# A change to a kernel

A Trainium2 kernel in raw Bass. Each change is traced through the code before it is run; then its result is given, and at the end why.

## The inputs

The reference program's inputs, by name, type and shape:

~~~text
x: float32 [8192, 128]
adj: float32 [8192, 8192]
L0_gnn_W: float32 [128, 128]
L0_ffn_gate_w: float32 [128, 8]
L0_ffn_gate_b: float32 [8]
L0_ffn_W1: float32 [8, 128, 256]
L0_ffn_b1: float32 [8, 256]
L0_ffn_W2: float32 [8, 256, 128]
L0_ffn_b2: float32 [8, 128]
L1_gnn_weight: float32 [256, 128]
L1_gnn_bias: float32 [128]
L1_ffn_Wg: float32 [128, 8]
L1_ffn_bg: float32 [8]
L1_ffn_W1: float32 [8, 128, 256]
L1_ffn_b1: float32 [8, 256]
L1_ffn_W2: float32 [8, 256, 128]
L1_ffn_b2: float32 [8, 128]
~~~

## The kernel

This version passes the check below. Parts that the changes do not touch are left out, as marked.

~~~python
from contextlib import ExitStack
import numpy as np
import concourse.bass as bass
from concourse import mybir
F32 = mybir.dt.float32
F32R = mybir.dt.float32r
ALU = mybir.AluOpType
ACT = mybir.ActivationFunctionType
AX = mybir.AxisListType
P = 128
N = 8192
D = 128
E = 8
H = 256
TOPK = 2
PW = 1024
NP = N // PW
JB = N // P
TT = PW // P
CH = 512
CT = CH // P
NC = PW // CH
RING = 4
WIDE = 2 * RING
WT = 2 * E * H // PW
UNITS = NC * E
LEAD = 3
LN_EPS = 1e-5
ROW_TILES = NP * TT * 8
def schedule(kind, tiles=JB, lead=0):
    at = {}
    def put(pos, *what):
        at.setdefault(pos, []).append(what)
    def front(s, c):
        put(s - 1, "own_sum", 1, c)
        put(s + 2, "own_turn", 1, c)
        put(s + 4, "graph_out", 1, c)
        put(s + 6, "moments", 1, c)
        put(s + 8, "normalise", 1, c)
        put(s + 10, "turn", 1, c)
        put(s + 12, "gate", 1, c)
        put(s + 14, "softmax", 1, c)
        put(s + 16, "choose", 1, c)
        put(s + 18, "weights_turn", 1, c)
    def units(s, spacing, back, c):
        for e in range(E):
            put(s + spacing * e, "unit", back, c, e)
            put(s + spacing * (e + 1), "second", back, c, e)
# ... lines 49 to 84 left out
        for k in range(tiles):
            if slots[k] == pos:
                yield ("tile", JB - tiles + k)
        if pos < JB - 1:
            yield from at.get(pos - (lead if tiles else 0), ())
        elif pos == JB - 1:
            for late in range(pos - (lead if tiles else 0), JB):
                yield from at.get(late, ())
def ahead(tiles):
    return LEAD * JB // max(tiles, 1) if tiles else 0
ORDER = ("unit", "second", "save", "add")
CLOSE = RING - 1
AFTER = {CLOSE: (("close", 0), ("saved", 0)), 7: (("degrees", 0), ("next1", 0)), 15: (("next2", 0),),
         17: (("next_hi", 0),), 23: (("next3", 0), ("next1", 1)), 31: (("next2", 1),), 33: (("next_hi", 1),),
         39: (("next3", 1), ("low_out", 0)), 43: (("low_out", 1),), 47: (("low_add", 0),), 51: (("low_add", 1),)}
def row_pass(p):
    rows = [[("row", t, c) for c in range(p, NP)] for t in range(TT)]
    cols = [[("col", jb) for jb in range(t * p, (t + 1) * p)] for t in range(TT)]
    if p == 1:
        return sum(rows, []) + sum(cols, [])
    return sum((r + c for r, c in zip(rows, cols)), [])
def index(G, jb):
    if isinstance(G, int) and G < NP:
        return LOW + sum(JB - q * TT for q in range(G)) + jb - G * TT
    return G * JB + jb
LOW = sum(p * TT for p in range(NP))
class Steps:
    def __init__(self, eng, sem):
        self.eng, self.sem, self.done, self.shift = eng, sem, 0, None
    def loop(self, var, first, per, times):
        self.shift, self.start, self.per, self.times = (var - first) * per, self.done, per, times
    def end_loop(self):
        assert self.done == self.start + self.per, (self.done - self.start, self.per)
        self.done, self.shift = self.start + self.per * self.times, None
    def wait(self, ins):
        ins.then_inc(self.sem, 1)
        self.done += 1
        self.eng.wait_ge(self.sem, self.done if self.shift is None else self.shift + self.done)
def two_layers(nc, x, adj_rows, adj_cols, w_gnn0, w_gnn1_own, w_gnn1_agg, bias_gnn1, w_experts,
               b1, b2, w_gate, b_gate, ident_in, select_in, below_in, out):
    ctx = ExitStack()
    with ctx:
        def sb(name, shape, dt=F32):
            return ctx.enter_context(nc.sbuf_tensor(name, shape, dt))
        def sem(name):
            return ctx.enter_context(nc.semaphore(name))
# ... lines 131 to 134 left out
        a_hi = sb("a_hi", [P, RING, PW], F32R)
        a_lo = sb("a_lo", [P, RING, PW], F32R)
        with nc.sbuf_tensor("early", [P, WIDE - RING, PW], F32) as early:
            pass
        w_hi = sb("w_hi", [P, WT, PW], F32R)
        w_lo = sb("w_lo", [P, WT, PW], F32R)
        xn = sb("xn", [P, TT, D])
        xt_hi = sb("xt_hi", [P, NC, CH], F32R)
        xt_lo = sb("xt_lo", [P, NC, CH], F32R)
# ... lines 144 to 156 left out
        ident = sb("ident", [P, P])
# ... lines 158 to 164 left out
        ones = sb("ones", [P, 1], F32R)
# ... lines 166 to 170 left out
        deg = sb("deg", [P, TT])
# ... lines 172 to 188 left out
        acc = ctx.enter_context(nc.psum_tensor("acc", [P, NC, CH], F32))
        hid = ctx.enter_context(nc.psum_tensor("hid", [P, 2, CH], F32))
        cwb = ctx.enter_context(nc.psum_tensor("cwb", [P, CH], F32))
        yps = ctx.enter_context(nc.psum_tensor("yps", [P, CH], F32))
        mix = ctx.enter_context(nc.psum_tensor("mix", [P, NC, CH], F32))
        consts_in = sem("consts_in")
        x_in = sem("x_in")
        landed = [sem(f"landed{i}") for i in range(WIDE)]
        consts_hi = sem("consts_hi")
        consts_lo = sem("consts_lo")
        row_sum_act = sem("row_sum_act")
        row_sum_dve = sem("row_sum_dve")
        w_hi_made = sem("w_hi_made")
        w_lo_made = sem("w_lo_made")
        a_hi_made = sem("a_hi_made")
        a_lo_made = sem("a_lo_made")
        a_used = sem("a_used")
        y_made = sem("y_made")
        y_hi_made = sem("y_hi_made")
        y_lo_made = sem("y_lo_made")
        acc_saved = sem("acc_saved")
        xn_made = sem("xn_made")
        xt_psum = sem("xt_psum")
        xt_hi_made = sem("xt_hi_made")
        xt_lo_made = sem("xt_lo_made")
# ... lines 214 to 237 left out
        deg_made = sem("deg_made")
        deg_rooted = sem("deg_rooted")
# ... lines 240 to 248 left out
        LATER = NP - 1
        def turns(G, layer, again, c):
            return G * NC + c if layer == 0 else NC * NP + (G - NP) * 2 * NC + 2 * c + again
        def tile_use(G, jb):
            before = ROW_TILES * RING // WIDE + WT - LOW
            return (before + index(G, jb)) // RING if isinstance(G, int) \
                else G * (JB // RING) + (before + jb) // RING
        def panel(t, G, layer, n=TT, first=0):
            if isinstance(G, int):
                a = (G - layer * NP) * TT + first
                return t[:, a:a + n]
            return t[:, bass.ds((G - layer * NP) * TT + first, n)]
        passes = [row_pass(p) for p in range(NP)]
        summed = {}
        for p in range(NP):
            for what, *n in passes[p]:
                if what == "row":
                    k = len(summed)
                    summed[(p, *n)] = (k % 2 == 0, k // 2 + 1)
        def wait_freed(eng, p, item):
            what, *n = item
            if what == "col":
                eng.wait_ge(a_lo_made, index_low(p, n[0]) + 1)
            else:
                by_act, count = summed[(p, *n)]
                eng.wait_ge(row_sum_act if by_act else row_sum_dve, count)
        def wide(k):
            s = k % WIDE
            return raw[:, s] if s < RING else early[:, s - RING]
        def index_low(p, jb):
            return sum(q * TT for q in range(p)) + jb
        block = ctx.enter_context(nc.Block())
        @block.sync
        def _(sp):
            sp.dma_start(xs[:], x).then_inc(x_in, 16)
            for t, src in consts:
                sp.dma_start(t[:], src).then_inc(consts_in, 16)
            for p in range(NP):
                for k, (what, *n) in enumerate(passes[p]):
# ... lines 288 to 290 left out
                    src = adj_rows[p * TT + n[0], n[1]] if what == "row" else adj_cols[p, n[0]]
                    sp.dma_start(wide(k), src).then_inc(landed[k % WIDE], 16)
            def weight_tiles(layer):
                for i in range(WT):
                    if layer == 0:
                        wait_freed(sp, NP - 1, passes[NP - 1][i - WIDE])
                    else:
                        sp.wait_ge(a_lo_made, (NP + 1) * JB - RING + i + 1)
                    sp.dma_start(raw[:, i], w_experts[layer, i]).then_inc(landed[i], 16)
            def col_tiles(G, layer, skip=0):
                for jb in range((G * TT if layer == 0 else 0), JB):
                    if jb >= skip:
                        sp.wait_ge(a_lo_made, index(G, jb) - RING + 1)
                    src = adj_cols[G - layer * NP, jb] if isinstance(G, int) else \
                        adj_cols[bass.ds(G - layer * NP, 1), jb].rearrange("o p n -> (o p) n")
                    sp.dma_start(raw[:, jb % RING], src).then_inc(landed[jb % RING], 16)
            weight_tiles(0)
            sp.wait_ge(w_lo_made, WT)
# ... lines 309 to 323 left out
        def _(pe):
            def three(o, l_hi, l_lo, r_hi, r_lo, start, stop):
                pe.matmul(o, l_hi, r_hi, start=start, stop=False)
                pe.matmul(o, l_hi, r_lo, start=False, stop=False)
                return pe.matmul(o, l_lo, r_hi, start=False, stop=stop)
            def product(jb, first, last):
                s = jb % RING
                for hi_or_lo, left in ((a_hi, y_hi), (a_lo, y_hi), (a_hi, y_lo)):
                    for c in range(NC):
                        mm = pe.matmul(acc[:, c], left[:, jb], hi_or_lo[:, s, c * CH:(c + 1) * CH],
                                       start=(first and hi_or_lo is a_hi and left is y_hi),
                                       stop=(last and left is y_lo))
                mm.then_inc(a_used, 1)
            def low_tile(p, jb):
                if jb == 0 and p > 1:
                    pe.wait_ge(acc_saved, p - 1)
                    pe.wait_ge(deg_made, p)
                if jb % CT == 0:
                    pe.wait_ge(y_lo_made, jb // CT + 1)
                pe.wait_ge(a_lo_made, index_low(p, jb) + 1)
                for part in (a_hi, a_lo):
                    for c in range(NC):
                        pe.matmul(hid[:, c], ones[:].broadcast_to([P, P]), part[:, jb % RING, c * CH:(c + 1) * CH],
                                  start=(jb == 0 and part is a_hi), stop=(jb == p * TT - 1 and part is a_lo))
                product(jb, jb == 0, jb == p * TT - 1)
            def tile(G, layer, jb, first_panel):
                first = jb == (G * TT if layer == 0 else 0)
                if first:
                    pe.wait_ge(acc_saved, G + LATER)
                if first_panel and jb % CT == 0:
                    pe.wait_ge(y_lo_made, layer * NP * NC + jb // CT + 1)
                pe.wait_ge(a_lo_made, index(G, jb) + 1)
                product(jb, first, jb == JB - 1)
            def low_out(n, c):
                pe.wait_ge(acc_saved, n + 1)
                if n > 0:
                    pe.wait_ge(low_added, (n - 1) * NC + c + 1)
                for t in range(CT):
                    mm = pe.matmul(mix[:, c, t * P:(t + 1) * P], acc_s[:, c, t * P:(t + 1) * P], wg0[:],
                                   start=True, stop=True)
                mm.then_inc(graph_psum, 1)
            def bank_free(G, c):
                if isinstance(G, int) and G == 0:
                    pe.wait_ge(low_added, (LATER - 1) * NC + c + 1)
                else:
                    pe.wait_ge(out_added, (G - 1) * NC + c + 1)
            def turn_chunk(G, layer, again, c):
                if layer == 1 and not again:
                    bank_free(G, c)
                pe.wait_ge(xn_made, turns(G, layer, again, c) + 1)
                for t in range(CT):
                    mm = pe.transpose(mix[:, c, t * P:(t + 1) * P], xn[:, c * CT + t], ident[:])
                mm.then_inc(xt_psum, 1)
            def graph_out(G, layer, c):
                pe.wait_ge(acc_saved, G + 1 + LATER)
                if layer == 0:
                    bank_free(G, c)
                if layer == 1:
                    pe.wait_ge(xt_lo_made, turns(G, 1, 0, c) + 1)
                for t in range(CT):
                    o = mix[:, c, t * P:(t + 1) * P]
                    col = slice(t * P, (t + 1) * P)
                    if layer == 1:
                        pe.matmul(o, xt_hi[:, c, col], wg1_own_hi[:], start=True, stop=False)
                        pe.matmul(o, xt_hi[:, c, col], wg1_own_lo[:], start=False, stop=False)
                        pe.matmul(o, xt_lo[:, c, col], wg1_own_hi[:], start=False, stop=False)
                    mm = pe.matmul(o, acc_s[:, c, col], (wg1_agg if layer else wg0)[:],
                                   start=(layer == 0), stop=True)
                mm.then_inc(graph_psum, 1)
            def gates(G, layer, c):
                pe.wait_ge(xt_lo_made, turns(G, layer, layer, c) + 1)
                ge = slice(layer * E, (layer + 1) * E)
                for t in range(CT):
                    col = slice(t * P, (t + 1) * P)
                    mm = three(mix[:, c, t * E:(t + 1) * E], xt_hi[:, c, col], xt_lo[:, c, col],
                               gate_hi[:, ge], gate_lo[:, ge], True, True)
                mm.then_inc(gate_psum, 1)
            def weights_turn(G, c):
                pe.wait_ge(cw_made, G * NC + c + 1)
                for t in range(CT):
                    mm = pe.transpose(mix[0:2 * E, c, t * P:(t + 1) * P], cw_pair[:, t].bitcast(F32), ident[:])
                mm.then_inc(cwt_psum, 1)
            def unit(G, layer, c, e):
                u = G * UNITS + c * E + e
# ... lines 408 to 420 left out
            def second(G, layer, c, e):
# ... lines 422 to 426 left out
                for half in range(2):
# ... lines 428 to 435 left out
                    pe.matmul(yps[:], l_hi, g_lo[:, half], start=False,
                              stop=(e == E - 1 and half == 1)).then_inc(y_done, 1)
            def add(G, c):
                pe.wait_ge(y_saved, G * NC + c + 1)
                for t in range(CT):
                    mm = pe.transpose(mix[:, c, t * P:(t + 1) * P], turn[:, t], ident[:])
                mm.then_inc(out_psum, 1)
            def run(G, kind, layer, e_layer, tiles=JB, first_panel=False):
                for what, *n in schedule(kind, tiles):
                    if what == "tile":
                        tile(G, layer, n[0], first_panel)
                        continue
                    back, c, *e = n
                    if what == "low_out":
                        low_out(LATER - 1, c)
                    if what == "own_turn" and e_layer == 1:
                        turn_chunk(G - back, 1, 0, c)
                    elif what == "graph_out":
                        graph_out(G - back, e_layer, c)
                    elif what == "turn":
                        turn_chunk(G - back, e_layer, e_layer, c)
                    elif what == "gate":
                        gates(G - back, e_layer, c)
                    elif what == "weights_turn":
                        weights_turn(G - back, c)
                    elif what == "unit":
                        unit(G - back, e_layer, c, *e)
                    elif what == "second":
                        second(G - back, e_layer, c, *e)
                    elif what == "add":
                        add(G - back, c)
            pe.wait_ge(consts_lo, 1)
            for p in range(NP):
                for k, (what, *n) in enumerate(passes[p]):
                    if what == "col":
                        low_tile(p, n[0])
                    for stage, c in AFTER.get(k, ()) if p > 1 else ():
                        if stage == "low_out":
                            low_out(p - 2, c)
            run(0, "first", 0, 0, first_panel=True)
            run(1, "second", 0, 0, JB - TT)
            for G in range(2, NP):
                run(G, "steady", 0, 0, JB - G * TT)
            run(NP, "finish", 1, 0, first_panel=True)
            pe.wait_ge(w_lo_made, 2 * WT)
            run(NP + 1, "second", 1, 1)
            with pe.Fori(NP + 2, 2 * NP) as G:
                run(G, "steady", 1, 1)
            run(2 * NP, "finish", 1, 1, tiles=0)
        @block.scalar
        def _(sc):
            def copy(o, i):
                return nc.scalar.activation(o, i, ACT.Copy)
            sc.wait_ge(consts_in, 16 * len(consts))
            copy(select_r[:], select[:])
            for full, hi, _ in splits:
                ins = copy(hi[:], full[:])
            ins.then_inc(consts_hi, 1)
            def next_y(count, p, layer, half):
                sc.wait_ge(y_made, count + 1)
                if isinstance(p, int) and p == NP and half == 0:
                    sc.wait_ge(a_used, NP * JB)
                copy(panel(y_hi, p, layer, CT, half * CT), turn[:]).then_inc(y_hi_made, 1)
            def save_low(n):
                sc.wait_ge(a_used, sum(q * TT for q in range(n + 2)))
                if n > 0:
                    sc.wait_ge(graph_psum, n * NC)
                copy(acc_s[:], acc[:]).then_inc(acc_saved, 1)
            def high(full, s, use, at, used):
                sc.wait_ge(landed[s], (use + 1) * 16)
                if used is not None:
                    sc.wait_ge(a_used, used)
                copy(a_hi[:, at], full).then_inc(a_hi_made, 1)
            for p in range(NP):
                for k, (what, *n) in enumerate(passes[p]):
                    s, use = k % WIDE, (p * JB + k) // WIDE
                    if what == "col":
                        i = index_low(p, n[0])
                        high(wide(k), s, use, i % RING, i - RING + 1 if i >= RING else None)
                    elif summed[(p, *n)][0]:
                        if n[0] == 0 and p > 1:
                            sc.wait_ge(deg_made, p - 1)
                        sc.wait_ge(landed[s], (use + 1) * 16)
                        nc.scalar.activation(wide(k), wide(k), ACT.Copy,
                                             accum_out=sums[:, p % 2, n[0], n[1]:n[1] + 1]).then_inc(row_sum_act, 1)
                    for stage, half in AFTER.get(k, ()):
                        if stage == "saved" and p > 1:
                            save_low(p - 2)
                        elif stage == "next_hi" and p > 0:
                            next_y((p - 1) * NC + half, p - 1, 0, half)
            def weights(layer):
                for i in range(WT):
                    n = ROW_TILES // WIDE if layer == 0 else tile_use(NP + 1, 0)
                    if layer == 0 and i == 0:
                        sc.wait_ge(a_lo_made, LOW)
                        sc.wait_ge(row_sum_dve, len(summed) // 2)
                    sc.wait_ge(landed[i], (n + 1) * 16)
                    copy(w_hi[:, i], raw[:, i]).then_inc(w_hi_made, 1)
            def tile(G, jb, shift):
                high(raw[:, jb % RING], jb % RING, tile_use(G, jb) + shift, jb % RING, index(G, jb) - RING + 1)
            def turned(G, layer, again, c):
                sc.wait_ge(xt_psum, turns(G, layer, again, c) + 1)
                copy(xt_hi[:, c], mix[:, c]).then_inc(xt_hi_made, 1)
            def unit(G, layer, c, e):
                start = isinstance(G, int) and G == 0 and c + e == 0
                for half in range(2):
                    v = (G * UNITS + c * E + e) * 2 + half
                    sc.wait_ge(hid_psum, v + 1)
                    if not start:
                        sc.wait_ge(g_lo_made, v - 1)
                    b = (layer, e * 2 + half)
                    nc.scalar.activation(act[:, half], hid[:, half], ACT.Gelu,
                                         bias=eb1[:, b[0], b[1]:b[1] + 1]).then_inc(gelu_made, 1)
                for half in range(2):
                    v = (G * UNITS + c * E + e) * 2 + half
                    sc.wait_ge(scaled, v + 1)
                    if not start:
                        sc.wait_ge(y_done, v - 1)
                    copy(g_hi[:, half], act[:, half]).then_inc(g_hi_made, 1)
            def save(G, c, nexts):
                sc.wait_ge(y_done, (G * UNITS + (c + 1) * E) * 2)
                if nexts is not None:
                    sc.wait_ge(y_lo_made, nexts)
                if not (isinstance(G, int) and G == 0 and c == 0):
                    sc.wait_ge(out_psum, G * NC + c)
                copy(turn[:].rearrange("p t d -> p (t d)"), yps[:]).then_inc(y_saved, 1)
            def run(G, kind, layer, e_layer, tiles=JB, shift=0):
                nexts = NP * NC if kind == "finish" and tiles else None
                for what, *n in schedule(kind, tiles, ahead(tiles)):
                    if what == "tile":
                        tile(G, n[0], shift)
                        continue
                    back, c, *e = n
                    if what == "acc":
                        sc.wait_ge(a_used, index(G - 1, JB - 1) + 1)
                        if isinstance(G, int) and G == 1:
                            sc.wait_ge(graph_psum, LATER * NC)
                        copy(acc_s[:], acc[:]).then_inc(acc_saved, 1)
                    elif what == "own_turn" and e_layer == 1:
                        turned(G - back, 1, 0, c)
                    elif what == "turn":
                        turned(G - back, e_layer, e_layer, c)
                    elif what == "gate" and e_layer == 0:
                        q = (G - back) * NC + c
                        sc.wait_ge(logits_made, q + 1)
                        nc.scalar.activation(pr[:], lg[:], ACT.Exp).then_inc(exp_made, 1)
                    elif what == "weights_turn":
                        q = (G - back) * NC + c
                        sc.wait_ge(cwt_psum, q + 1)
                        copy(cw_t[:, c], mix[0:2 * E, c]).then_inc(cwt_made, 1)
                    elif what == "unit":
                        unit(G - back, e_layer, c, *e)
                    elif what == "save":
                        save(G - back, c, nexts)
                    elif what == "next2" and kind == "finish":
                        next_y(nexts, back + NP, 1, c)
                        nexts += 1
                    elif what == "next_hi":
                        next_y((NP - 1) * NC + c, NP - 1, 0, c)
                    elif what == "saved":
                        save_low(LATER - 1)
            weights(0)
            run(0, "first", 0, 0)
            run(1, "second", 0, 0, JB - TT)
            for G in range(2, NP):
                run(G, "steady", 0, 0, JB - G * TT)
            run(NP, "finish", 1, 0)
            weights(1)
            run(NP + 1, "second", 1, 1, shift=WT // RING)
            with sc.Fori(NP + 2, 2 * NP) as G:
                run(G, "steady", 1, 1, shift=WT // RING)
            run(2 * NP, "finish", 1, 1, tiles=0)
        @block.gpsimd
        def _(pool):
            def root(t, n, made, done, count):
                pool.wait_ge(made, count + 1)
                nc.gpsimd.tensor_tensor(t[:, 0:n], t[:, 0:n], minus_half[:, 0:n], ALU.pow).then_inc(done, 1)
            def rows_of(p):
                root(deg, TT, deg_made, deg_rooted, p)
                for half in range(NC):
                    root(n_rstd, CT, next_var, next_rstd, p * NC + half)
            def rank_of(q):
                pool.wait_ge(compared, q + 1)
                eq = cmp_eq[:].rearrange("p t a b -> p t (a b)")
                nc.gpsimd.tensor_tensor(eq, eq, below[:].unsqueeze(1).broadcast_to([P, CT, E * E]),
                                        ALU.mult).then_inc(pool_step, 1)
                pool.wait_ge(pool_step, q + 1)
                nc.gpsimd.tensor_tensor(cmp_gt[:], cmp_gt[:], cmp_eq[:], ALU.add).then_inc(rank_made, 1)
            def unit(G, c, e):
                for half in range(2):
                    pool.wait_ge(g_hi_made, (G * UNITS + c * E + e) * 2 + half + 1)
                    nc.gpsimd.tensor_tensor(g_lo[:, half], act[:, half], g_hi[:, half].bitcast(F32),
                                            ALU.subtract).then_inc(g_lo_made, 1)
            def next_low(i):
                pool.wait_ge(y_hi_made, NP * NC + i + 1)
                y = slice(i * CT, (i + 1) * CT)
                nc.gpsimd.tensor_tensor(y_lo[:, y], turn[:], y_hi[:, y].bitcast(F32),
                                        ALU.subtract).then_inc(y_lo_made, 1)
            def run(G, kind, tiles=JB):
                for what, *n in schedule(kind, tiles, ahead(tiles)):
                    if what == "tile":
                        continue
                    back, c, *e = n
                    if what == "moments":
                        root(rstd, CT, token_var, token_rstd, (G - back) * NC + c)
                    elif what == "softmax":
                        rank_of((G - back) * NC + c)
                    elif what == "unit":
                        unit(G - back, c, *e)
                    elif what == "next3" and kind == "finish":
                        next_low(back * NC + c)
                    elif what == "next1" and kind == "finish":
                        root(n_rstd, CT, next_var, next_rstd, NP * NC + back * NC + c)
            nc.gpsimd.memset(minus_half[:], -0.5).then_inc(half_set, 1)
            pool.wait_ge(half_set, 1)
            with pool.Fori(0, NP) as p:
                rows_of(p)
            run(1, "second", JB - TT)
            for G in range(2, NP):
                run(G, "steady", JB - G * TT)
            run(NP, "finish")
            run(NP + 1, "second")
            with pool.Fori(NP + 2, 2 * NP) as G:
                run(G, "steady")
            run(2 * NP, "finish", tiles=0)
        @block.vector
        def _(ve):
            v = nc.vector
            steps = Steps(ve, dve_step)
            steps.wait(v.memset(ones[:].bitcast(F32), 1.0))
            ve.wait_ge(consts_hi, 1)
            for full, hi, lo in splits:
                ins = v.tensor_tensor(lo[:], full[:], hi[:].bitcast(F32), ALU.subtract)
            ins.then_inc(consts_lo, 1)
            ve.wait_ge(x_in, 16)
            def moments(p, layer, first, n, st, m, r, var_sem):
                v.memset(pad[:], 0.0)
                for t in range(n):
                    ins = v.bn_stats(st[:, t], panel(xs, p, layer, 1, first + t).rearrange("p o d -> p (o d)"))
                steps.wait(ins)
                v.memset(pad[:], 0.0)
                for t in range(n):
                    ins = v.bn_aggr(m[:, t], st[:, t])
                steps.wait(ins)
                v.tensor_scalar(r[:, 0:n], m[:, 0:n, 1], LN_EPS, None, ALU.add).then_inc(var_sem, 1)
            def next1(p, layer, half):
                moments(p, layer, half * CT, CT, n_stats, n_mv, n_rstd, next_var)
            def next2(count, p, layer, half, scale):
                ve.wait_ge(next_rstd, count + 1)
                if count > 0:
                    ve.wait_ge(y_lo_made, count)
                if scale:
                    steps.wait(v.tensor_tensor(n_rstd[:], n_rstd[:],
                                               (d_is[:, half * CT + p * TT:half * CT + p * TT + CT] if isinstance(p, int)
                                                else d_is[:, bass.ds(p * TT + half * CT, CT)]), ALU.mult))
                for t in range(CT):
                    ins = v.tensor_scalar(turn[:, t], panel(xs, p, layer, 1, half * CT + t).rearrange("p o d -> p (o d)"),
                                          n_mv[:, t, 0:1], n_rstd[:, t:t + 1], ALU.subtract, ALU.mult)
                ins.then_inc(y_made, 1)
            def next3(count, p, layer, half):
                ve.wait_ge(y_hi_made, count + 1)
                v.tensor_tensor(panel(y_lo, p, layer, CT, half * CT), turn[:],
                                panel(y_hi, p, layer, CT, half * CT).bitcast(F32),
                                ALU.subtract).then_inc(y_lo_made, 1)
            def degrees(p):
                ve.wait_ge(deg_rooted, p + 1)
                scale = d_is[:, p * TT:(p + 1) * TT] if isinstance(p, int) else d_is[:, bass.ds(p * TT, TT)]
                steps.wait(v.tensor_copy(scale, deg[:]))
            def low(full, at, i):
                ve.wait_ge(a_hi_made, i + 1)
                v.tensor_tensor(a_lo[:, at], full, a_hi[:, at].bitcast(F32),
                                ALU.subtract).then_inc(a_lo_made, 1)
            def close(p):
                for mine, done in ((True, row_sum_act), (False, row_sum_dve)):
                    ve.wait_ge(done, max(n for q, (by_act, n) in summed.items() if by_act == mine and q[0] <= p))
                if p > 0:
                    ve.wait_ge(a_used, index_low(p + 1, 0))
                    diag = act[:].rearrange("p c (t n) -> p (c t) n", n=P)
                    steps.wait(v.tensor_tensor(diag, hid[:].rearrange("p c (t n) -> p (c t) n", n=P),
                                               ident[:].unsqueeze(1).broadcast_to([P, TT, P]), ALU.mult))
                    steps.wait(v.tensor_reduce(sums[:, p % 2, :, p - 1], diag, AX.X, ALU.add))
                v.tensor_reduce(deg[:], sums[:, p % 2, :, max(p - 1, 0):], AX.X, ALU.add).then_inc(deg_made, 1)
            def low_out(p, c):
                add_rows(p, c, (p - 1) * NC + c)
                ins = v.memset(pad[:], 0.0)
                ins.then_inc(low_added, 1)
            def add_rows(G, c, count):
                ve.wait_ge(graph_psum, count + 1)
                for t in range(CT):
                    xt = xs[:, G * TT + c * CT + t]
                    col = G * TT + c * CT + t
                    ins = v.scalar_tensor_tensor(xt, mix[:, c, t * P:(t + 1) * P], d_is[:, col:col + 1], xt,
                                                 ALU.mult, ALU.add)
                steps.wait(ins)
            def after(stage, p, half):
                if stage == "degrees":
                    degrees(p)
                elif stage == "next1":
                    next1(p, 0, half)
                elif stage == "next2":
                    next2(p * NC + half, p, 0, half, True)
                elif stage == "next3":
                    next3(p * NC + half, p, 0, half)
                elif stage == "close":
                    close(p)
                elif stage == "low_add" and p > 0:
                    low_out(p, half)
            for p in range(NP):
                for k, (what, *n) in enumerate(passes[p]):
                    s, use = k % WIDE, (p * JB + k) // WIDE
                    if what == "col":
                        low(wide(k), n[0] % RING, index_low(p, n[0]))
                    elif not summed[(p, *n)][0]:
                        ve.wait_ge(landed[s], (use + 1) * 16)
                        v.tensor_reduce(sums[:, p % 2, n[0], n[1]:n[1] + 1], wide(k), AX.X,
                                        ALU.add).then_inc(row_sum_dve, 1)
                    for stage, half in AFTER.get(k, ()) if p > 0 else ():
                        after(stage, p - 1, half)
            def weights(layer):
                for i in range(WT):
                    ve.wait_ge(w_hi_made, layer * WT + i + 1)
                    v.tensor_tensor(w_lo[:, i], raw[:, i], w_hi[:, i].bitcast(F32),
                                    ALU.subtract).then_inc(w_lo_made, 1)
            def tile(G, jb):
                low(raw[:, jb % RING], jb % RING, index(G, jb))
            def turned(G, layer, again, c):
                ve.wait_ge(xt_hi_made, turns(G, layer, again, c) + 1)
                v.tensor_tensor(xt_lo[:, c], mix[:, c], xt_hi[:, c].bitcast(F32),
                                ALU.subtract).then_inc(xt_lo_made, 1)
            def own_sum(G, c):
                v.tensor_tensor(xn[:, c * CT:(c + 1) * CT], panel(y_hi, G, 1, CT, c * CT).bitcast(F32),
                                panel(y_lo, G, 1, CT, c * CT).bitcast(F32), ALU.add).then_inc(xn_made, 1)
            def graph_out(G, layer, c):
                if layer == 0:
                    add_rows(G, c, (LATER + G) * NC + c)
                    return
                ve.wait_ge(graph_psum, (LATER + G) * NC + c + 1)
                for t in range(CT):
                    m = mix[:, c, t * P:(t + 1) * P]
                    ins = v.tensor_tensor(m, m, bias1[:], ALU.add)
                steps.wait(ins)
                xt = panel(xs, G, 1, CT, c * CT).rearrange("p t d -> p (t d)")
                steps.wait(v.scalar_tensor_tensor(xt, mix[:, c], 0.0, xt, ALU.max, ALU.add))
            def normalise(G, layer, c):
                ve.wait_ge(token_rstd, G * NC + c + 1)
                for t in range(CT):
                    ins = v.tensor_scalar(xn[:, c * CT + t],
                                          panel(xs, G, layer, 1, c * CT + t).rearrange("p o d -> p (o d)"),
                                          mv[:, t, 0:1], rstd[:, t:t + 1], ALU.subtract, ALU.mult)
                ins.then_inc(xn_made, 1)
            def gates(G, layer, c):
                ve.wait_ge(gate_psum, G * NC + c + 1)
                bg = gate_b[:, layer * E:(layer + 1) * E].unsqueeze(1).broadcast_to([P, CT, E])
                steps.wait(v.tensor_tensor(lg[:], mix[:, c, 0:CT * E].rearrange("p (t e) -> p t e", e=E),
                                           bg, ALU.add))
                if layer == 0:
                    steps.wait(v.tensor_reduce(top[:], lg[:], AX.X, ALU.max))
                    v.tensor_tensor(lg[:], lg[:], top[:].unsqueeze(2).broadcast_to([P, CT, E]),
                                    ALU.subtract).then_inc(logits_made, 1)
            def softmax(G, c):
                ve.wait_ge(exp_made, G * NC + c + 1)
                steps.wait(v.tensor_reduce(top[:], pr[:], AX.X, ALU.add))
                steps.wait(v.reciprocal(inv[:], top[:]))
                steps.wait(v.tensor_tensor(pr[:], pr[:], inv[:].unsqueeze(2).broadcast_to([P, CT, E]),
                                           ALU.mult))
            def compare(score):
                other = score[:].unsqueeze(2).broadcast_to([P, CT, E, E])
                own = score[:].unsqueeze(3).broadcast_to([P, CT, E, E])
                steps.wait(v.tensor_tensor(cmp_gt[:], other, own, ALU.is_gt))
                v.tensor_tensor(cmp_eq[:], other, own, ALU.is_equal).then_inc(compared, 1)
            def choose(G, layer, c):
                ve.wait_ge(rank_made, G * NC + c + 1)
                steps.wait(v.tensor_reduce(rank[:], cmp_gt[:], AX.X, ALU.add))
                if layer == 0:
                    ins = v.scalar_tensor_tensor(cw[:], rank[:], TOPK - 0.5, pr[:], ALU.is_lt, ALU.mult)
                else:
                    ins = v.tensor_scalar(cw[:], rank[:], TOPK - 0.5, None, ALU.is_lt)
                steps.wait(ins)
                steps.wait(v.tensor_copy(cw_pair[:, :, 0:E], cw[:]))
                v.tensor_tensor(cw_pair[:, :, E:2 * E], cw[:], cw_pair[:, :, 0:E].bitcast(F32),
                                ALU.subtract).then_inc(cw_made, 1)
            def unit(G, c, e):
                u = G * UNITS + c * E + e
                for half in range(2):
                    if half == 0:
                        ve.wait_ge(cwb_psum, u + 1)
                    ve.wait_ge(gelu_made, 2 * u + half + 1)
                    v.tensor_tensor(act[:, half], act[:, half], cwb[:], ALU.mult).then_inc(scaled, 1)
            def add(G, layer, c):
                ve.wait_ge(out_psum, G * NC + c + 1)
                xt = panel(xs, G, layer, CT, c * CT).rearrange("p t d -> p (t d)")
                v.tensor_tensor(xt, xt, mix[:, c], ALU.add).then_inc(out_added, 1)
            def run(G, kind, layer, e_layer, tiles=JB):
                for what, *n in schedule(kind, tiles, ahead(tiles)):
                    if what == "tile":
                        tile(G, n[0])
                        continue
                    back, c, *e = n
                    if what == "own_sum" and e_layer == 1:
                        own_sum(G - back, c)
                    elif what == "own_turn" and e_layer == 1:
                        turned(G - back, 1, 0, c)
                    elif what == "graph_out":
                        graph_out(G - back, e_layer, c)
                    elif what == "moments":
                        moments(G - back, e_layer, c * CT, CT, stats, mv, rstd, token_var)
                    elif what == "normalise":
                        normalise(G - back, e_layer, c)
                    elif what == "turn":
                        turned(G - back, e_layer, e_layer, c)
                    elif what == "gate":
                        gates(G - back, e_layer, c)
                    elif what == "softmax":
                        if e_layer == 0:
                            softmax(G - back, c)
                        compare(lg if e_layer else pr)
                    elif what == "choose":
                        choose(G - back, e_layer, c)
                    elif what == "unit":
                        unit(G - back, c, *e)
                    elif what == "add":
                        add(G - back, e_layer, c)
                    elif kind == "first":
                        after(what, NP - 1, c)
                    elif what == "next1":
                        if back == NP - 1 and c == 0:
                            ve.wait_ge(out_added, NP * NC)
                        next1(NP + back, 1, c)
                    elif what == "next2":
                        next2((NP + back) * NC + c, NP + back, 1, c, False)
            def loop(first, layer):
                with ve.Fori(first, first + NP - 2) as G:
                    steps.loop(G, first, STEPS, NP - 2)
                    run(G, "steady", layer, layer)
                    steps.end_loop()
# ... lines 871 to 880 left out
STEPS = 18
def program(nc, shapes):
    args = [nc.dram_tensor("in_" + name, shape, F32, kind="ExternalInput").ap() for name, shape in shapes]
    out = nc.dram_tensor("out", (P, JB, D), F32, kind="ExternalOutput").ap()
    two_layers(nc, *args, out)
# ... lines 886 to 889 left out
    def lay(a):
        return np.ascontiguousarray(a)
# ... lines 892 to 925 left out
~~~

## The check

Each version is built for the chip and then run in the instruction-level simulator with its race detector on. The run must end, and the outputs must be finite and agree with the reference within bounds. A version can fail by a data race, a semaphore race, a deadlock, NaN or inf, wrong values, a read of memory that it has not written, or a refusal by the build. The simulator fills memory that was never written with NaN and refuses most reads of bytes that still belong to an earlier tile. The race detector takes semaphore waits and drains, with what follows from them, as order. Queue order serves between TensorE's matmuls and transposes, except in the row-tile case below; on another engine it does not order a compute instruction's write after an earlier compute instruction's read, whatever the distance. It also counts as data races, when nothing orders them, two engines on one PSUM bank and 32-partition quadrant, reads included; two matmuls from different row tiles of one tiling mode into one bank and quadrant; and two Pool instructions in which different Q7 cores both read or both write the same 16 partitions, the cores being counted from each operand's start partition. A wait on an engine's compute instruction covers its earlier compute instructions. Most reads of SBUF or PSUM bytes last written under another tensor's name are refused, padding included.

## Change 1, to the kernel above

~~~diff
--- before.py
+++ after.py
@@ -94,9 +94,13 @@
     return LEAD * JB // max(tiles, 1) if tiles else 0
 ORDER = ("unit", "second", "save", "add")
 CLOSE = RING - 1
-AFTER = {CLOSE: (("close", 0), ("saved", 0)), 7: (("degrees", 0), ("next1", 0)), 15: (("next2", 0),),
-         17: (("next_hi", 0),), 23: (("next3", 0), ("next1", 1)), 31: (("next2", 1),), 33: (("next_hi", 1),),
-         39: (("next3", 1), ("low_out", 0)), 43: (("low_out", 1),), 47: (("low_add", 0),), 51: (("low_add", 1),)}
+AFTER = {CLOSE: (("sum_hi", 0), ("sum_lo", 0), ("sum_cols", 0), ("saved", 0)), 6: (("close", 0),),
+         8: (("degrees_root", 0),), 9: (("degrees", 0), ("next1", 0)), 10: (("next_root", 0),), 15: (("next2", 0),),
+         17: (("next_hi", 0),), 23: (("next3", 0), ("next1", 1)), 24: (("next_root", 1),), 31: (("next2", 1),),
+         33: (("next_hi", 1),), 39: (("next3", 1), ("low_out", 0)), 43: (("low_out", 1),), 47: (("low_add", 0),),
+         51: (("low_add", 1),)}
+def by_pool(jb):
+    return jb % 5 % 2 == 0
 def row_pass(p):
     rows = [[("row", t, c) for c in range(p, NP)] for t in range(TT)]
     cols = [[("col", jb) for jb in range(t * p, (t + 1) * p)] for t in range(TT)]
@@ -198,6 +202,11 @@
         consts_lo = sem("consts_lo")
         row_sum_act = sem("row_sum_act")
         row_sum_dve = sem("row_sum_dve")
+        col_added = sem("col_added")
+        col_cleared = sem("col_cleared")
+        sum_hi_made = sem("sum_hi_made")
+        sum_lo_made = sem("sum_lo_made")
+        col_sums_psum = sem("col_sums_psum")
         w_hi_made = sem("w_hi_made")
         w_lo_made = sem("w_lo_made")
         a_hi_made = sem("a_hi_made")
@@ -265,10 +274,22 @@
                 if what == "row":
                     k = len(summed)
                     summed[(p, *n)] = (k % 2 == 0, k // 2 + 1)
+        pooled = {}
+        for p in range(NP):
+            for jb in range(p * TT):
+                if by_pool(jb):
+                    pooled[p, jb] = len(pooled) + 1
+        added = xn[:].rearrange("p t d -> p (t d)")
+        def col_sums(p, c):
+            return hid[:, c] if p % 2 == 0 else (cwb, yps)[c][:]
+        def pooled_by(p):
+            return max(n for (q, _), n in pooled.items() if q <= p)
         def wait_freed(eng, p, item):
             what, *n = item
             if what == "col":
                 eng.wait_ge(a_lo_made, index_low(p, n[0]) + 1)
+                if by_pool(n[0]):
+                    eng.wait_ge(col_added, pooled[p, n[0]])
             else:
                 by_act, count = summed[(p, *n)]
                 eng.wait_ge(row_sum_act if by_act else row_sum_dve, count)
@@ -337,15 +358,22 @@
             def low_tile(p, jb):
                 if jb == 0 and p > 1:
                     pe.wait_ge(acc_saved, p - 1)
-                    pe.wait_ge(deg_made, p)
+                    pe.wait_ge(deg_made, p - 1)
                 if jb % CT == 0:
                     pe.wait_ge(y_lo_made, jb // CT + 1)
                 pe.wait_ge(a_lo_made, index_low(p, jb) + 1)
-                for part in (a_hi, a_lo):
+                for part in () if by_pool(jb) else (a_hi, a_lo):
                     for c in range(NC):
-                        pe.matmul(hid[:, c], ones[:].broadcast_to([P, P]), part[:, jb % RING, c * CH:(c + 1) * CH],
-                                  start=(jb == 0 and part is a_hi), stop=(jb == p * TT - 1 and part is a_lo))
+                        pe.matmul(col_sums(p, c), ones[:].broadcast_to([P, P]), part[:, jb % RING, c * CH:(c + 1) * CH],
+                                  start=(jb == 1 and part is a_hi), stop=False)
                 product(jb, jb == 0, jb == p * TT - 1)
+            def sum_cols(p):
+                pe.wait_ge(sum_lo_made, p)
+                for part in (xt_hi, xt_lo):
+                    for c in range(NC):
+                        mm = pe.matmul(col_sums(p, c), ones[:].broadcast_to([P, P]), part[:, c],
+                                       start=False, stop=(part is xt_lo))
+                mm.then_inc(col_sums_psum, 1)
             def tile(G, layer, jb, first_panel):
                 first = jb == (G * TT if layer == 0 else 0)
                 if first:
@@ -446,9 +474,11 @@
                         tile(G, layer, n[0], first_panel)
                         continue
                     back, c, *e = n
-                    if what == "low_out":
+                    if what == "sum_cols":
+                        sum_cols(NP - 1)
+                    elif what == "low_out":
                         low_out(LATER - 1, c)
-                    if what == "own_turn" and e_layer == 1:
+                    elif what == "own_turn" and e_layer == 1:
                         turn_chunk(G - back, 1, 0, c)
                     elif what == "graph_out":
                         graph_out(G - back, e_layer, c)
@@ -470,7 +500,9 @@
                     if what == "col":
                         low_tile(p, n[0])
                     for stage, c in AFTER.get(k, ()) if p > 1 else ():
-                        if stage == "low_out":
+                        if stage == "sum_cols":
+                            sum_cols(p - 1)
+                        elif stage == "low_out":
                             low_out(p - 2, c)
             run(0, "first", 0, 0, first_panel=True)
             run(1, "second", 0, 0, JB - TT)
@@ -501,6 +533,9 @@
                 if n > 0:
                     sc.wait_ge(graph_psum, n * NC)
                 copy(acc_s[:], acc[:]).then_inc(acc_saved, 1)
+            def sum_hi(p):
+                sc.wait_ge(col_added, pooled_by(p))
+                copy(xt_hi[:].rearrange("p c n -> p (c n)"), added).then_inc(sum_hi_made, 1)
             def high(full, s, use, at, used):
                 sc.wait_ge(landed[s], (use + 1) * 16)
                 if used is not None:
@@ -519,7 +554,9 @@
                         nc.scalar.activation(wide(k), wide(k), ACT.Copy,
                                              accum_out=sums[:, p % 2, n[0], n[1]:n[1] + 1]).then_inc(row_sum_act, 1)
                     for stage, half in AFTER.get(k, ()):
-                        if stage == "saved" and p > 1:
+                        if stage == "sum_hi" and p > 1:
+                            sum_hi(p - 1)
+                        elif stage == "saved" and p > 1:
                             save_low(p - 2)
                         elif stage == "next_hi" and p > 0:
                             next_y((p - 1) * NC + half, p - 1, 0, half)
@@ -529,6 +566,7 @@
                     if layer == 0 and i == 0:
                         sc.wait_ge(a_lo_made, LOW)
                         sc.wait_ge(row_sum_dve, len(summed) // 2)
+                        sc.wait_ge(col_added, len(pooled))
                     sc.wait_ge(landed[i], (n + 1) * 16)
                     copy(w_hi[:, i], raw[:, i]).then_inc(w_hi_made, 1)
             def tile(G, jb, shift):
@@ -592,6 +630,8 @@
                         nexts += 1
                     elif what == "next_hi":
                         next_y((NP - 1) * NC + c, NP - 1, 0, c)
+                    elif what == "sum_hi":
+                        sum_hi(NP - 1)
                     elif what == "saved":
                         save_low(LATER - 1)
             weights(0)
@@ -610,10 +650,21 @@
             def root(t, n, made, done, count):
                 pool.wait_ge(made, count + 1)
                 nc.gpsimd.tensor_tensor(t[:, 0:n], t[:, 0:n], minus_half[:, 0:n], ALU.pow).then_inc(done, 1)
-            def rows_of(p):
-                root(deg, TT, deg_made, deg_rooted, p)
-                for half in range(NC):
+            def after(stage, p, half):
+                if stage == "degrees_root":
+                    root(deg, TT, deg_made, deg_rooted, p)
+                elif stage == "next_root":
                     root(n_rstd, CT, next_var, next_rstd, p * NC + half)
+            def add_col(p, k, jb):
+                if jb == 0:
+                    if p > 1:
+                        pool.wait_ge(sum_lo_made, p - 1)
+                    nc.gpsimd.memset(added, 0.0).then_inc(col_cleared, 1)
+                    pool.wait_ge(col_cleared, p)
+                else:
+                    pool.wait_ge(col_added, pooled[p, jb] - 1)
+                pool.wait_ge(landed[k % WIDE], ((p * JB + k) // WIDE + 1) * 16)
+                nc.gpsimd.tensor_tensor(added, added, wide(k), ALU.add).then_inc(col_added, 1)
             def rank_of(q):
                 pool.wait_ge(compared, q + 1)
                 eq = cmp_eq[:].rearrange("p t a b -> p t (a b)")
@@ -648,8 +699,15 @@
                         root(n_rstd, CT, next_var, next_rstd, NP * NC + back * NC + c)
             nc.gpsimd.memset(minus_half[:], -0.5).then_inc(half_set, 1)
             pool.wait_ge(half_set, 1)
-            with pool.Fori(0, NP) as p:
-                rows_of(p)
+            for p in range(NP):
+                for k, (what, *n) in enumerate(passes[p]):
+                    if what == "col" and by_pool(n[0]):
+                        add_col(p, k, n[0])
+                    for stage, half in AFTER.get(k, ()) if p > 0 else ():
+                        after(stage, p - 1, half)
+            for k in sorted(AFTER):
+                for stage, half in AFTER[k]:
+                    after(stage, NP - 1, half)
             run(1, "second", JB - TT)
             for G in range(2, NP):
                 run(G, "steady", JB - G * TT)
@@ -709,10 +767,13 @@
                 for mine, done in ((True, row_sum_act), (False, row_sum_dve)):
                     ve.wait_ge(done, max(n for q, (by_act, n) in summed.items() if by_act == mine and q[0] <= p))
                 if p > 0:
-                    ve.wait_ge(a_used, index_low(p + 1, 0))
+                    ve.wait_ge(col_sums_psum, p)
                     diag = act[:].rearrange("p c (t n) -> p (c t) n", n=P)
-                    steps.wait(v.tensor_tensor(diag, hid[:].rearrange("p c (t n) -> p (c t) n", n=P),
-                                               ident[:].unsqueeze(1).broadcast_to([P, TT, P]), ALU.mult))
+                    for c in range(NC):
+                        ins = v.tensor_tensor(diag[:, c * CT:(c + 1) * CT],
+                                              col_sums(p, c).rearrange("p (t n) -> p t n", n=P),
+                                              ident[:].unsqueeze(1).broadcast_to([P, CT, P]), ALU.mult)
+                    steps.wait(ins)
                     steps.wait(v.tensor_reduce(sums[:, p % 2, :, p - 1], diag, AX.X, ALU.add))
                 v.tensor_reduce(deg[:], sums[:, p % 2, :, max(p - 1, 0):], AX.X, ALU.add).then_inc(deg_made, 1)
             def low_out(p, c):
@@ -736,6 +797,11 @@
                     next2(p * NC + half, p, 0, half, True)
                 elif stage == "next3":
                     next3(p * NC + half, p, 0, half)
+                elif stage == "sum_lo" and p > 0:
+                    ve.wait_ge(sum_hi_made, p)
+                    v.tensor_tensor(xt_lo[:].rearrange("p c n -> p (c n)"), added,
+                                    xt_hi[:].rearrange("p c n -> p (c n)").bitcast(F32),
+                                    ALU.subtract).then_inc(sum_lo_made, 1)
                 elif stage == "close":
                     close(p)
                 elif stage == "low_add" and p > 0:
~~~

### Trace

1. The diff, in order.
- `AFTER`: key 3 gains `sum_hi`, `sum_lo`, `sum_cols`. `close` moves from 3 to 6, `degrees` and `next1` 0 from 7 to 9. `degrees_root` (8) and `next_root` (10, 24) are new. `by_pool` is new.
- Five semaphores: `col_added`, `col_cleared`, `sum_hi_made`, `sum_lo_made`, `col_sums_psum`.
- `pooled`, `added` (a view of `xn`), `col_sums` (`hid`, or `cwb`/`yps` for odd p), `pooled_by`; `wait_freed` gains a `col_added` wait.
- PE: `low_tile` waits `deg_made` p-1 and skips pooled tiles; `sum_cols` is new; an `if` becomes `elif`.
- Scalar: `sum_hi`, plus a wait in `weights(0)`.
- Pool: the loop is unrolled, with `add_col` and `after`.
- Vector: `close` waits `col_sums_psum` and multiplies per bank; `sum_lo` writes `xt_lo`.

2. Which tiles go where. `jb % 5 % 2 == 0` holds for residues 0, 2, 4. In pass 1 (jb 0..7) Pool takes 0, 2, 4, 5, 7 and PE takes 1, 3, 6. jb 0 is always pooled, so the clear at `jb == 0` always happens. jb 1 is always PE's, so `start=(jb == 1 and part is a_hi)` opens both banks. `sum_cols` adds `xt_hi` and `xt_lo` with `start=False` and stops on `xt_lo`. Each bank opens once, and every tile is counted exactly once. `added` is [128, 1024]; its column c*512+n lands in `xt_hi[:, c, n]`, matching `part[:, jb % RING, c * CH:...]`. The values agree up to fp32 rounding.

3. Pool's own chain. In pass 1 the memset raises `col_cleared` to 1 and Pool waits for p=1; the first add raises `col_added` to 1. At jb 2, `pooled[1,2]-1` = 1. In pass 2, jb 0 waits `sum_lo_made >= 1`, clears, and waits `col_cleared >= 2`. In pass 7 the waits are 6 and 7. Every read-modify-write of `added` follows a wait on its predecessor, as the Trainium skill's GPSIMD page requires where cores could differ. All operands are SBUF fp32, so no PSUM reaches Pool.

4. Could the raw slot be refilled under Pool? `wait_freed` adds `col_added >= pooled[p, n[0]]`, so item k+8 is loaded after Pool's read. The landed value `((p * JB + k) // WIDE + 1) * 16` is the one Scalar uses: for p=1, k=56 it is 16*16. The next DMA on that slot waits for Pool, so no later increment can meet this wait. The lines calling `wait_freed` (288-290) are left out. Weights for raw slots 0..3 wait on items 56..59. The `early` slots overlap `w_hi`, which Scalar writes only after `col_added >= len(pooled)`. That hole is shut.

5. `xt_hi`/`xt_lo` reuse. Does `sum_hi(2)`, pass 3, overwrite what `sum_cols(1)` reads? PE issues `sum_cols(1)` in pass 2 at k=3, before the pass-2 columns, which begin at k=6. Scalar's highs of pass 2 wait `a_used` up to i-3 = 20, above the 8 of pass 1, so they cover it. In pass 7 `sum_cols(6)` follows jb 0..2 (k=1..3), and later highs wait on products beyond 171. Vector's write of `xt_lo` inherits this through `sum_hi_made`. Vector's read of `xt_hi` precedes the next `sum_hi` by `sum_lo_made` → Pool → `col_added`. The main phase's `turned` waits `xt_psum`, from a PE transpose behind `sum_cols(7)`.

6. `xn` in the main phase. `normalise` writes it after Vector waited `sum_hi_made` 7, which stands behind every Pool add and Scalar's read. Vector's own read in `sum_lo` is covered by the `steps.wait` calls in `close(7)`. The first writer of the bytes is the Pool memset under the name `xn`, so no unwritten read occurs.

7. PSUM banks. Pass p writes parity p; `close(p-1)` reads the other parity during pass p. Is `deg_made >= p-1` enough? `close(p-2)` raises it to p-1, and that is the last reader of the parity being restarted. For p=3: `deg_made >= 2` means `close(1)` has read `cwb` and `yps`. `sum_cols(p-1)` writes its own parity, guarded in pass p-1. `close(p)` waits `col_sums_psum >= p`, raised after the last matmul. No bank sees PE and Vector together. Main-phase writes to `cwb`/`yps` depend on `cw_made`, from Vector after `close(7)`; `hid` was last read by `close(6)`. `unit` is partly left out.

8. Deadlock in pass 7, the tightest: one row, then columns 0..6 at k=1..7. Scalar highs at k=1..3 need `a_used` 165..167, all from pass 6. Then come `sum_hi(6)`, needing Pool's pass-6 adds, and `save_low(5)`. PE jb 0 waits `acc_saved` 6 (that save) and `deg_made` 6 (`close(5)`, pass 6). Had the old `deg_made` 7 stayed, it would block; it is gone. Pool at k=1 waits `sum_lo_made` 6, Vector's k=3, whose lows need only those highs. PE at k=3 runs `sum_cols(6)`; Vector at k=6 runs `close(6)`, whose lows at k=4..6 need `a_used` 168..170, reached by jb 0 and 1, before `sum_cols`. Pool roots at k=8 and Vector reads at k=9. Item 9 needs slot k=1 released, including Pool's add, already enabled. The cycle does not close.

9. Roots. Order per pass is deg, n_rstd half 0, half 1, as in `rows_of`. `next_root` at 10 and 24 follows `next1` at 9 and 23 and precedes `next2` at 15 and 31. Pass 7's set is issued by the loop over `sorted(AFTER)` with NP-1.

10. `sums` parity. Scalar waits `deg_made >= p-1` at its first row; each pass has an even row count, so the first row is always Scalar's. `close` at k=6 rather than 3 still finishes in its own pass. Vector's rows follow `deg_rooted` of the earlier close. `close` writes two products and waits on the second, which covers both; each takes one PSUM input, so it is legal.

11. `run(0, "first")`. The schedule lines that place the `AFTER` entries are left out. The printed dispatch has branches for `sum_cols`, `sum_hi`, and `after(what, NP - 1, c)` on Vector, where unknown stages fall through. `sum_hi` stands before `saved`, and needs only Pool's finished adds. The `elif` separates distinct names, so it changes nothing.

12. Weighing. The riskiest new access is `sum_hi` rewriting `xt_hi` with no direct wait on `sum_cols`; the `a_used` wait in `high` closes it. Next is `cwb`/`yps` reuse, held by `deg_made >= p-1`. What remains is the placement of new stages in the omitted schedule. The forecast is a pass.

Verdict before the run: it passes the check (chance of passing: 82 in 100).

### Result

The version passed the check.

## Why change 1 passed

A near version failed with a data race:

~~~text
RaceCondition: Single-core race (core 0)
WRITE(w_hi) without proper synchronization with prior op READ(early) which is Pool instruction #167, but this WRITE is only synchronized with Pool instructions through #164.
Prior Instruction I-18495 :  PL TensorTensor wait:S[landed4]>=1024 out=[dt.float32@xn_set:[[1024, 128], [1, 1024]]] in=[dt.float32@xn_set:[[1024, 128], [1, 1024]], dt.float32@early_set:[[4096, 128], [1, 1024]]] op=AluOpType.add  update:S[col_added]++1
[cut]
~~~

From that version to this one:

~~~diff
--- before.py
+++ after.py
@@ -567,4 +567,5 @@
                         sc.wait_ge(a_lo_made, LOW)
                         sc.wait_ge(row_sum_dve, len(summed) // 2)
+                        sc.wait_ge(col_added, len(pooled))
                     sc.wait_ge(landed[i], (n + 1) * 16)
                     copy(w_hi[:, i], raw[:, i]).then_inc(w_hi_made, 1)
~~~

The new risk is Pool's read of raw adjacency tiles. `add_col` reads `wide(k)`, and for slots 4 to 7 that is `early`. `early` was allocated and released just before `w_hi`; with `WT` = 4 both hold four 1024-column fp32 slots, and the message shows that they overlap.

In `weights(0)` Scalar overwrites those bytes. `sc.wait_ge(a_lo_made, LOW)` covers Vector's reads, and `sc.wait_ge(row_sum_dve, len(summed) // 2)` covers its row sums. Neither orders Pool's last adds before the write. The weight DMA for slot 0 waits on item 56 of pass 7, which is a row.

The near version lacks `sc.wait_ge(col_added, len(pooled))`. Its message names Pool's add with `landed4>=1024`. That is pass 7, k = 60: (448 + 60) // 8 + 1 = 64, times 16 is 1024. The tile is jb 52, which Pool takes since 52 % 5 = 2. Its slot is 4, the first of `early`. The write to `w_hi` was ordered only through Pool #164, while this read is #167.

The added wait covers the last add, jb 55, and so all earlier ones. The deciding rule, that a write needs semaphore order after another engine's read, comes from the stated check and the message. The simulator pass does not settle the chip's behaviour.

The trace in hindsight. The forecast was right. Step 4 decided it: it names the overlap of `early` with `w_hi` and quotes `col_added >= len(pooled)` as the closing wait. Step 12 ranks the reuse of `xt_hi` and then `cwb`/`yps` higher, though the near version failed at the place step 4 closed.

Step 4 also rested on left-out lines for the call of `wait_freed`, and step 11 on the left-out part of `schedule` that places the new stages. Step 7 left part of `unit` open. The result settles these doubts for the simulator: the placement deadlocked nowhere, and no race was found on `hid`, `cwb` or `yps`. The claim in step 8 that the old `deg_made` wait would block is not run.

To carry over. When another engine begins to read a buffer whose bytes are later reused under a second name, check that the first writer of the new name waits for that engine's last read as well as for the earlier readers; a count of landed DMAs or of another engine's work does not cover it unless what is counted is itself ordered after that read.
